# A change to a kernel

A Trainium2 kernel in raw Bass. Each change is traced through the code before it is run; then its result is given, and at the end why.

## The inputs

The reference program's inputs, by name, type and shape:

~~~text
L0_attn_x: float32 [2, 1024, 128]
L0_attn_wq: float32 [16, 64, 128]
L0_attn_wk: float32 [16, 64, 128]
L0_attn_wv: float32 [16, 64, 128]
L0_attn_wo: float32 [128, 1024]
L0_ffn_Wqkv: float32 [6, 128, 3072]
L0_ffn_q_scale: float32 [6, 64]
L0_ffn_k_scale: float32 [6, 64]
L0_ffn_Wo: float32 [6, 1024, 128]
L0_ffn_ln_g: float32 [6, 128]
L0_ffn_ln_b: float32 [6, 128]
L0_ffn_W1: float32 [6, 128, 682]
L0_ffn_b1: float32 [6, 682]
L0_ffn_W2: float32 [6, 341, 128]
L0_ffn_b2: float32 [6, 128]
L1_attn_norm_w: float32 [128]
L1_attn_Wq: float32 [128, 1024]
L1_attn_Wkv: float32 [128, 2048]
L1_attn_Wo: float32 [1024, 128]
L1_attn_q_gamma: float32 [16, 64]
L1_attn_k_gamma: float32 [16, 64]
L1_ffn_router_w: float32 [16, 128]
L1_ffn_bias: float32 [16]
L1_ffn_gate_w: float32 [16, 128, 128]
L1_ffn_up_w: float32 [16, 128, 128]
L1_ffn_down_w: float32 [16, 128, 128]
L1_ffn_sh_gate_w: float32 [128, 256]
L1_ffn_sh_up_w: float32 [128, 256]
L1_ffn_sh_down_w: float32 [256, 128]
~~~

## The kernel

This version passes the check below. Parts that the changes do not touch are left out, as marked.

~~~python
from contextlib import ExitStack
import numpy as np
import concourse.bass as bass
from concourse import mybir
from concourse.alu_op_type import AluOpType as ALU
F32 = mybir.dt.float32
F32R = mybir.dt.float32r
BF16 = mybir.dt.bfloat16
ACT = mybir.ActivationFunctionType
AX = mybir.AxisListType
P = 128
B, S, D = 2, 1024, 128
N = B * S
NT = N // P
H, DH = 16, 64
PAIRS = H // 2
LAYERS = 6
WIN = 32
# ... lines 19 to 21 left out
CH = 512
NCH = N // CH
E, F = 16, 128
NE = E + 2
GROUPS, TOP_GROUPS, TOP_K, ROUTE_SCALE = 4, 2, 4, 2.5
LN_EPS = 1e-5
# ... lines 28 to 32 left out
START = 4
def spread(ap, axis, n):
    a = ap.unsqueeze(axis)
    shape = list(a.shape)
    shape[axis] = n
    return a.broadcast_to(shape)
class Chain:
    def __init__(self, engine, sem, start=0):
        self.engine, self.sem, self.start, self.count = engine, sem, start, 0
    def link(self, instruction):
        instruction.then_inc(self.sem, 1)
        self.count += 1
        self.engine.wait_ge(self.sem, self.start + self.count)
def start_semaphores(nc, stage, sems):
    with nc.sbuf_tensor(stage + "_scratch", [P, len(sems)], F32) as scratch, nc.Block() as block:
        @block.gpsimd
        def _(pool):
            for i, sem in enumerate(sems):
                nc.gpsimd.memset(scratch[:, i:i + 1], 0.0).then_inc(sem, START)
# ... lines 52 to 57 left out
def tensors(ctx, nc, prefix):
    def sb(name, shape, dt=F32):
        return ctx.enter_context(nc.sbuf_tensor(prefix + name, shape, dt))
    def ps(name, shape, dt=F32):
        return ctx.enter_context(nc.psum_tensor(prefix + name, shape, dt))
    def sem(name):
        return ctx.enter_context(nc.semaphore(prefix + name))
    return sb, ps, sem
def norm_statistics(nc, dve, link, x, stats, mv, count):
    for t in range(count):
        last = nc.vector.bn_stats(stats[:, t, :], x[:, t, :])
    link(last)
    for t in range(count):
# ... lines 71 to 76 stand in the diff
        mv = sb("mv", [P, NT, 2])
        veps = sb("veps", [P, NT])
        rstd = sb("rstd", [P, NT])
        xn = sb("xn", [P, NT, D])
# ... lines 81 to 100 stand in the diff
            nc.gpsimd.memset(m.ones[:, :], 1.0)
            for b in range(B):
# ... lines 103 to 143 stand in the diff
    UNITS = B * TB
    groups_of = [i % TB // 2 + 1 for i in range(UNITS)]
    owner = [o for n in groups_of for o in {1: "d", 2: "ad", 3: "add", 4: "adad"}[n]]
    NG = len(owner)
    chunks_of = [1 if i % TB < 4 else 2 for i in range(UNITS)]
# ... lines 149 to 151 left out
        return i // UNITS * NG + sum(groups_of[:i % UNITS]) + r
    def chunk(i, c=0):
        return i // UNITS * NCK + sum(chunks_of[:i % UNITS]) + c
    def by(engine, o):
# ... lines 156 to 164 stand in the diff
        prob = sb("prob", [P, 4, 2, S])
        probT = (sb("probT0", [P, 2, 4, CH]), sb("probT1", [P, 2, 8, CH]))
        OT = sb("OT", [P, CH])
        nmax = sb("nmax", [P, 2, 2, 2])
# ... lines 169 to 173 left out
        total = sb("total", [P, 2, 2])
        rinv = sb("rinv", [P, 2, 2])
        scale = sb("scale", [P, 2, 2, 2])
        psS = ps("psS", [P, 2, 2, BANK])
# ... lines 178 to 197 stand in the diff
            return START + 6 + g * UNITS + i
        def large(i):
            return i // TB * 4 + max(0, i % TB - 4)
        def width(i, c):
            keys = (i % TB + 1) * P
            return min(keys, CH) if c == 0 else keys - CH
        PIECES = {1: (0, 0), 2: (1, 0), 3: (0, 1), 5: (1, 1), 6: (2, 0), 7: (2, 1)}
        @block.sync
# ... lines 206 to 214 stand in the diff
                sp.wait_ge(pm_ps, use(g, 5))
                sp.dma_start(wo[:, :], d["a_wo"][bass.ds(g, 1)].rearrange("g f d -> (g f) d")).then_inc(wo_in, 16)
                sp.wait_ge(pm_ps, use(g, 8))
                load(wa, g + 1, wa_in)
            sp.wait_ge(wa_in, START + (PAIRS + 1) * 16)
            sp.wait_ge(wb_in, START + (PAIRS + 1) * 16)
            sp.wait_ge(wo_in, START + (PAIRS + 1) * 16)
        @block.tensor
        def _(pe):
            def scores(g, i, c):
                b, qi, n, s = i // TB % B, i % TB, width(i, c), chunk(i, c)
                pe.wait_ge(exp_done, START + g * 2 * NCK + 2 * (s - 1))
                if c == 0 and qi == 0:
                    pe.wait_ge(pm_out, use(g, i) - 5)
# ... lines 229 to 265 left out
            def project(n, w, b, x, c):
                pe.wait_ge(pm_out, n)
                cols = slice(b * S + c * CH, b * S + (c + 1) * CH)
                if x < 2:
                    nc.tensor.matmul(psM[:, :], w[:, x, :], m.xnT[:, cols], start=True, stop=True).then_inc(pm_ps, 1)
                else:
                    for j in range(4):
                        tokens = slice(b * S + c * CH + j * P, b * S + c * CH + (j + 1) * P)
                        last = nc.tensor.matmul(psM[:, j * P:(j + 1) * P], m.xnT[:, tokens], w[:, 2, :], start=True, stop=True)
                    last.then_inc(pm_ps, 1)
            def project_out(n, g, k):
                pe.wait_ge(pm_out, n)
                pe.wait_ge(ot_ready, START + 4 * g + k + 2)
                nc.tensor.matmul(psM[:, :], wo[:, :], OT[:, :], start=True, stop=True).then_inc(pm_ps, 1)
            pe.wait_ge(wb_in, START + 16)
# ... lines 281 to 286 stand in the diff
            for g in range(0, PAIRS):
                for i in range(UNITS):
                    qi, half = i % TB, i // TB
                    scores(g, i + 1, 0)
# ... lines 291 to 329 left out
        def _(act):
# ... lines 331 to 336 left out
            def values_out(n, b, c):
                act.wait_ge(pm_ps, n + 1)
                t = b * TB + 4 * c
                nc.scalar.activation(V[:, t:t + 4, :], psM[:, :].rearrange("p (t f) -> p t f", f=P), ACT.Copy)\
                    .then_inc(pm_out, 1)
            def exponentials(g, i, c):
                s, n = chunk(i, c), width(i, c)
                act.wait_ge(max_done, START + g * NCK + s + 1)
                if c == 0:
                    act.wait_ge(t_ps, START + TAIL + g * NG + group(i - 3))
                for e in range(2):
                    nc.scalar.activation(prob[:, i % 4, e, c * CH:c * CH + n], psS[:, s % 2, e, 0:n], ACT.Exp,
                                         bias=nmax[:, i % 2, c, e:e + 1], accum_out=rsum[:, i % 2, c, e:e + 1])\
                        .then_inc(exp_done, 1)
            def factors(g, i):
                act.wait_ge(diff_done, START + g * LARGE + large(i) + 1)
                nc.scalar.activation(factor[:, i % 2, :, :], diff[:, i % 2, :, :], ACT.Exp).then_inc(factor_done, 1)
            def heads_out(g, k):
# ... lines 355 to 363 stand in the diff
                    exponentials(g, i, 0)
                    if qi == 0:
                        values_out(use(g, i) - 1, half, 1)
# ... lines 367 to 380 left out
            for i in (-2, -1):
                for r in (0, 2):
                    copy_out(act, PAIRS, i, r, copy, ev_act)
            act.wait_ge(pv_ps, START + 4 * PAIRS + 1)
            act.wait_ge(pm_ps, use(PAIRS, 0) + 1)
            nc.scalar.activation(OT[:, :], psO[:, :], ACT.Copy).then_inc(ot_ready, 1)
        @block.gpsimd
        def _(pool):
            def normalise(g, i, c):
                n = width(i, c)
# ... lines 391 to 396 stand in the diff
                        normalise(g, i, c)
        @block.vector
        def _(dve):
            v = nc.vector
            def keys_out(n, b, c):
                dve.wait_ge(pm_ps, n + 1)
                v.tensor_copy(KT[:, b * S + c * CH:b * S + (c + 1) * CH], psM[:, :]).then_inc(pm_out, 1)
            def add_out(n, k):
                dve.wait_ge(pm_ps, n + 1)
                cols = slice(k % 4 * CH, (k % 4 + 1) * CH)
                v.tensor_tensor(m.branchT[:, cols], m.branchT[:, cols], psM[:, :], ALU.add).then_inc(pm_out, 1)
# ... lines 408 to 419 left out
            def scales(g, i):
                dve.wait_ge(exp_done, START + g * 2 * NCK + 2 * chunk(i + 1))
                dve.wait_ge(norm_done, START + g * NCK + chunk(i - 1))
                if chunks_of[i] == 1:
                    v.reciprocal(scale[:, i % 2, 0, :], rsum[:, i % 2, 0, :]).then_inc(scale_done, 1)
                    return
                u = START + g * 3 * LARGE + 3 * large(i)
                dve.wait_ge(factor_done, START + g * LARGE + large(i) + 1)
                v.tensor_tensor(parts[:, i % 2, :, :], factor[:, i % 2, :, :], rsum[:, i % 2, :, :], ALU.mult)\
                    .then_inc(sum_done, 1)
                dve.wait_ge(sum_done, u + 1)
                v.tensor_tensor(total[:, i % 2, :], parts[:, i % 2, 0, :], parts[:, i % 2, 1, :], ALU.add).then_inc(sum_done, 1)
                dve.wait_ge(sum_done, u + 2)
                v.reciprocal(rinv[:, i % 2, :], total[:, i % 2, :]).then_inc(sum_done, 1)
# ... lines 434 to 442 stand in the diff
                    if qi in (1, 5):
                        add_out(use(g, i) - 1, 2 * half - 2 + qi // 4)
                    elif qi in (3, 6):
                        keys_out(use(g, i) - 1, 1 - half, qi // 6)
                    for r in mine("d", i - 2, False):
                        copy_out(dve, g, i - 2, r, v.tensor_copy, ev_dve)
# ... lines 449 to 459 left out
class Turns:
# ... lines 461 to 464 left out
    def __init__(self):
        first = [(-1, name) for name in ("k0", "k1", "q0", "q1")]
# ... lines 467 to 471 left out
    def number(self, region, layer, n, name, whose):
        turns = self.regions[region]
        i = turns.index((n, name))
        return self.through(region, layer, i, whose)
# ... lines 476 to 482 left out
    def entering(self, region, layer, whose):
        return self.through(region, layer, -1, whose)
    def bank(self, region, n, name):
        return self.regions[region].index((n, name)) % 2
    def emptied(self, region, layer, n, name):
# ... lines 488 to 494 left out
        return who, self.entering(region, layer, who)
def windowed_layers(nc, m, d):
    W = H * DH
    Q, K = 0, 1
    T4 = CH // P
    turns = Turns()
# ... lines 501 to 516 stand in the diff
        ss = sb("ss", [P, 2, H])
        rn = sb("rn", [P, 2, H])
        hat = sb("hat", [P, 2, 2, W])
        QT = sb("QT", [P, PAIRS, P])
        win = sb("win", [P, 2, P // WIN, PAIRS * DH])
        prob = sb("prob", [P, PAIRS, 2, 2 * WIN])
        probT = sb("probT", [P, PAIRS, P])
        mx = sb("mx", [P, H])
# ... lines 525 to 527 left out
        OT = m.xnT[:, W:2 * W].rearrange("p (h t) -> p h t", t=P)
        fxT = sb("fxT", [P, CH])
        fx = sb("fx", [P, T4, D])
        hid = sb("hid", [P, NF, CH])
        stats = sb("stats", [P, T4, 6])
        mv = sb("mv", [P, T4, 2])
        veps = sb("veps", [P, T4])
        rstd = sb("rstd", [P, T4])
        shift = sb("shift", [P, T4])
        idle = sb("idle", [P, 1])
        psA = ps("psA", [P, W])
# ... lines 539 to 562 stand in the diff
            return n % NT // 8 * (S + 1) + n % NT % 8 * P
        def fat(c):
            return at(4 * c)
        def tile(layer, n):
            return START + layer * NT + n
        def chunk(layer, c):
            return START + layer * NCH + c
        @block.sync
        def _(sp):
            def load_raw(layer):
                sp.dma_start(w_raw[:, :], d["b_wqkv"][bass.ds(layer, 1)].rearrange("l d f -> (l d) f")).then_inc(raw_in, 16)
            def load_wo(layer):
                sp.dma_start(wo[:, :, :], d["b_wo"][bass.ds(layer, 1)].rearrange("l p h d -> (l p) h d")).then_inc(wo_in, 16)
            def load_ffn(layer):
                sp.dma_start(w1[:, :], d["b_w1"][bass.ds(layer, 1)].rearrange("l d f -> (l d) f")).then_inc(ffn_in, 16)
                sp.dma_start(w2[:, :, :], d["b_w2"][bass.ds(layer, 1)].rearrange("l p c d -> (l p) c d")).then_inc(ffn_in, 16)
                sp.dma_start(cols[:, :], d["b_cols"][bass.ds(layer, 1)].rearrange("l p c -> (l p) c")).then_inc(ffn_in, 16)
            def windows(layer, n):
                u = n % 2
                sp.wait_ge(v_ready, tile(layer, n) + 1)
                sp.wait_ge(o_ps, tile(layer, n) + 1)
                for e in range(2):
                    h = 64 * e
                    sp.dma_start(win[h:h + 32, u, 0, :], v[P - WIN:P, 1 - u, e, :]).then_inc(win_in[u], 16)
# ... lines 587 to 595 stand in the diff
                sp.wait_ge(w_split, START + 3 * layer + 3)
                load_raw(layer + 1)
                sp.wait_ge(table_done, START + 8 * layer + 8)
                sp.dma_start(m.rot_scale[:, :, :], d["rot_scale"][bass.ds(layer + 1, 1)].rearrange("l a f -> (l a f)")
                             .partition_broadcast(P).rearrange("p (a f) -> p a f", f=DH)).then_inc(scale_in, 16)
                for n in range(6, 22):
                    windows(layer, n)
                    if n == 17:
                        sp.wait_ge(tr_ps, turns.number("body", layer, 15, "w", "all"))
                        load_wo(layer + 1)
                sp.wait_ge(tr_dve, turns.number("body", layer, 19, "Y", "dve"))
                load_ffn(layer + 1)
            for n in range(6, NT):
                windows(LAYERS - 1, n)
# ... lines 610 to 616 stand in the diff
            sp.wait_ge(win_even, START + LAYERS * NT * 80)
            sp.wait_ge(win_odd, START + LAYERS * NT * 80)
        @block.tensor
        def _(pe):
            def project(layer, n, what):
                ps_, third, done = {"v": (psA, 2, v_ps), "k": (psB, 1, k_ps), "q": (psA, 0, q_ps)}[what]
                if what == "v":
                    pe.wait_ge(xs_ready, chunk(layer, n // 4) + 1)
                    pe.wait_ge(sq_done, START + 2 * (tile(layer, n) - START))
                    pe.wait_ge(rot_done, START + 2 * (tile(layer, n) - START))
# ... lines 627 to 777 left out
        def _(act):
# ... lines 779 to 785 left out
            def square(layer, n, what):
                x = "kq".index(what)
                act.wait_ge((k_ps, q_ps)[x], tile(layer, n) + 1)
                act.wait_ge(ss_done, START + 2 * (tile(layer, n) - START) + x - 1)
                nc.scalar.activation(sq[:, x, :], (psB, psA)[x][:, :], ACT.Square).then_inc(sq_done, 1)
            def out(region, layer, n, name, dst):
                act.wait_ge(tr_ps, turns.number(region, layer, n, name, "all"))
                nc.scalar.activation(dst, psC[:, turns.bank(region, n, name), :].rearrange("p (h t) -> p h t", t=P), ACT.Copy)\
                    .then_inc(tr_act, 1)
            def exponential(layer, n):
                act.wait_ge(sub_done, tile(layer, n) + 1)
                nc.scalar.activation(prob[:, :, :, :], prob[:, :, :, :], ACT.Exp, scale=QK_SCALE).then_inc(exp_done, 1)
            def halo(region, layer, n):
                scale = 0.0 if (n + 2) % (S // P) == 0 else 1.0
                act.wait_ge(tr_act, turns.number(region, layer, n, "k1", "act"))
                act.wait_ge(s_ps, tile(layer, n) + 1)
# ... lines 802 to 819 stand in the diff
                c = n // 4 - 1
                act.wait_ge(tr_dve, turns.number(region, layer, n - 1, "w", "dve") if n > 4
                            else turns.entering(region, layer, "dve"))
                a = fat(c)
                nc.scalar.activation(fxT[0:64, :], m.xb[0:64, a + 1:a + 1 + CH], ACT.Copy)
                nc.scalar.activation(fxT[64:P, :], m.xb[64:P, a:a + CH], ACT.Copy).then_inc(fxT_ready, 1)
            def ffn_tokens(region, layer, n):
                act.wait_ge(fstat_done, chunk(layer, n // 4 - 1))
                out(region, layer, n, "F", fx[:, :, :])
            def ffn_normalise(layer, n):
                act.wait_ge(fshift_done, chunk(layer, n // 4 - 1) + 1)
# ... lines 831 to 844 left out
            def slot(region, layer, n, project_next=True, scores_next=True, ffn=True, attend=True, shifted=True):
                f = n % 4 if ffn else None
                split = n == 13 and region == "body"
# ... lines 848 to 877 left out
                if attend:
                    for g in range(2):
                        out(region, layer, n, f"o{g}", OT[:, 4 * g:4 * g + 4, :])
# ... lines 881 to 884 left out
                if scores_next:
                    halo(region, layer, n)
                if f == 0:
# ... lines 888 to 897 stand in the diff
                square(0, n, "q")
            for g in range(2):
                out("first", 0, -1, f"k{g}", KT[:, 0, 4 * g:4 * g + 4, WIN:WIN + P])
            for g in range(2):
                out("first", 0, -1, f"q{g}", QT[:, 4 * g:4 * g + 4, :])
            halo("first", 0, -1)
# ... lines 904 to 913 left out
        def _(dve):
            def weights_lo(layer, what):
                dve.wait_ge(w_upper, START + 3 * layer + "vkq".index(what) + 1)
                third = slice("qkv".index(what) * W, ("qkv".index(what) + 1) * W)
                nc.vector.tensor_tensor(w_lo[:, third], w_raw[:, third], w_hi[:, third], ALU.subtract).then_inc(w_split, 1)
# ... lines 919 to 967 left out
            def residual(region, layer, n):
                entering = n == 3 and region != "first"
# ... lines 970 to 1005 left out
                nc.vector.scalar_tensor_tensor(out=m.xa[:, a:a + CH], in0=psC[:, turns.bank(region, n, "Y"), :], scalar=b2,
                                               in1=m.xb[:, a:a + CH], op0=ALU.add, op1=ALU.add).then_inc(tr_dve, 1)
            def slot(region, layer, n, project_next=True, scores_next=True, ffn=True, attend=True):
                f = n % 4 if ffn else None
                split = n == 13 and region == "body"
# ... lines 1011 to 1037 left out
                    ffn_out(region, layer, n)
                if project_next:
                    rotate(layer, n + 2, "q", "sin")
                    if split:
# ... lines 1042 to 1049 stand in the diff
                    rotate(0, n, what, "cos")
                    rotate(0, n, what, "sin")
            subtract_maximum("first", 0, 0)
            for n in range(4):
                slot("first", 0, n, ffn=False)
            for layer in range(0, LAYERS - 1):
# ... lines 1056 to 1061 left out
        def _(pool):
            def chain(layer, n):
                return START + 4 + 6 * (tile(layer, n) - START + 1)
            def add(layer, n, what):
# ... lines 1066 to 1084 left out
            def shifted_lo(layer, c, count):
                pool.wait_ge(pchain, count)
                pool.wait_ge(xs_upper, chunk(layer, c) + 1)
                a, u = fat(c), c % 2
                nc.gpsimd.tensor_tensor(xs_lo[0:64, u, :], m.xa[0:64, a + 1:a + 1 + CH], xs_hi[0:64, u, :], ALU.subtract)
                nc.gpsimd.tensor_tensor(xs_lo[64:P, u, :], m.xa[64:P, a:a + CH], xs_hi[64:P, u, :], ALU.subtract)\
                    .then_inc(xs_ready, 1)
                pool.wait_ge(xs_ready, chunk(layer, c) + 1)
# ... lines 1093 to 1097 left out
            def slot(region, layer, n, project_next=True, scores_next=True, ffn=True, shifted=True):
# ... lines 1099 to 1114 left out
                if f == 0:
                    pool.wait_ge(fstat_done, chunk(layer, n // 4 - 1) + 1)
                    nc.gpsimd.tensor_tensor(rstd[:, :], veps[:, :], m.minus_half[:, 0:T4], ALU.pow).then_inc(frstd_done, 1)
                if project_next:
                    power(layer, n + 2, "k", count + 4)
                    clamp(layer, n + 2, "q")
                    if n >= 0:
                        pool.wait_ge(tr_ps, turns.number(region, layer, n - 1, "k1", "all") if inside
                                     else turns.entering(region, layer, "all") - 5)
# ... lines 1124 to 1131 stand in the diff
            clamp(0, 0, "q")
            normed(0, 0, "k", START + 3)
            for n in range(-1, 4):
                slot("first", 0, n, ffn=False, shifted=False)
            for layer in range(0, LAYERS - 1):
# ... lines 1137 to 1141 left out
def second_norm(nc, m, d):
    with ExitStack() as ctx:
        sb, ps, sem = tensors(ctx, nc, "n1_")
        stats = sb("stats", [P, NT, 6])
        mv = sb("mv", [P, NT, 2])
        eps_sum = sb("eps_sum", [P, NT])
        rstd = sb("rstd", [P, NT])
# ... lines 1149 to 1172 left out
        in_, dchain, x_ps, x_ready, stat_done, pow_done, xn_ready, n_ps, n_ready, logits_ps, score_done = map(sem, names)
        block = ctx.enter_context(nc.Block())
        T4 = CH // P
        @block.sync
        def _(sp):
            sp.dma_start(router_w[:, :], d["router_w"]).then_inc(in_, 16)
            sp.dma_start(bias[:, :], d["router_bias"].partition_broadcast(P)).then_inc(in_, 16)
            sp.dma_start(norm_w[:, :], d["c_norm_w"]).then_inc(in_, 16)
            sp.wait_ge(in_, 48)
        @block.tensor
        def _(pe):
            pe.wait_ge(dchain, 1)
            for t in range(NT):
                nc.tensor.transpose(psX[:, t // 4, (t % 4) * P:(t % 4 + 1) * P],
                                    m.branchT[:, t * P:(t + 1) * P], m.ident[:, :]).then_inc(x_ps, 1)
            for i in range(2 * NCH):
                src = (xn, xr)[i // NCH]
                pe.wait_ge(xn_ready, i // NCH + 1)
                if i >= 2:
                    pe.wait_ge(n_ready, i - 1)
                for j in range(T4):
                    last = nc.tensor.transpose(psN[:, i % 2, j * P:(j + 1) * P], src[:, (i % NCH) * T4 + j, :],
                                               m.ident[:, :])
                last.then_inc(n_ps, 1)
            pe.wait_ge(n_ready, NCH)
            pe.wait_ge(in_, 48)
            for t in range(NT):
                last = nc.tensor.matmul(psL[:, t, :], m.xnT[:, t * P:(t + 1) * P], router_w[:, :], start=True, stop=True)
            last.then_inc(logits_ps, 1)
        @block.scalar
        def _(act):
            act.wait_ge(in_, 48)
            for i in range(2 * NCH):
                act.wait_ge(n_ps, i + 1)
                cols = slice((i % NCH) * CH, (i % NCH + 1) * CH)
                if i < NCH:
                    nc.scalar.activation(m.xnT[:, cols], psN[:, i % 2, :], ACT.Copy).then_inc(n_ready, 1)
                else:
                    nc.scalar.activation(m.xrT[:, cols], psN[:, i % 2, :], ACT.Copy, scale=norm_w[:, 0:1])\
                        .then_inc(n_ready, 1)
            act.wait_ge(logits_ps, 1)
            nc.scalar.activation(score[:, :, :], psL[:, :, :], ACT.Sigmoid).then_inc(score_done, 1)
        @block.gpsimd
        def _(pool):
            for i, out in enumerate((rstd, rrms)):
                pool.wait_ge(stat_done, i + 1)
                nc.gpsimd.tensor_tensor(out[:, :], eps_sum[:, :], m.minus_half[:, 0:NT], ALU.pow).then_inc(pow_done, 1)
        @block.vector
        def _(dve):
            chain = Chain(dve, dchain)
# ... lines 1223 to 1287 left out
def capped_attention(nc, m, d):
    TB = S // P
    QW = S // 2
# ... lines 1291 to 1295 left out
    with ExitStack() as ctx:
        sb, ps, sem = tensors(ctx, nc, "c_")
# ... lines 1298 to 1301 left out
        wo = sb("wo", [P, D])
        qk = sb("qk", [P, NT, 2 * P])
        V = sb("V", [P, NT, P])
# ... lines 1305 to 1310 left out
        prob = sb("prob", [P, 2, 2, 2, QW])
# ... lines 1312 to 1315 left out
        OT = sb("OT", [P, QW])
# ... lines 1317 to 1324 left out
        with nc.Block() as block:
            @block.vector
            def _(dve):
                nc.vector.memset(acc[:, 1, :, :], 1.0)
                nc.vector.memset(heads[:, :], 0.0)
        block = ctx.enter_context(nc.Block())
# ... lines 1331 to 1335 left out
        def _(sp):
            sp.dma_start(gamma[:, :, :], d["c_gamma"].rearrange("a p x -> p a x")).then_inc(g_in, 16)
            sp.dma_start(w[:, :], d["c_wqkv"][0].rearrange("d x f -> d (x f)")).then_inc(w_in, 16)
            sp.dma_start(wo[:, :], d["c_wo"][0]).then_inc(wo_in, 16)
            for g in range(0, PAIRS):
                sp.wait_ge(pp_ps, use(g, 0, 8))
                sp.dma_start(wo[:, :], d["c_wo"][bass.ds(g, 1)].rearrange("g f d -> (g f) d")).then_inc(wo_in, 16)
                sp.wait_ge(pp_ps, use(g, 0, 8))
                sp.dma_start(w[:, :], d["c_wqkv"][bass.ds(g + 1, 1)].rearrange("g d x f -> (g d) (x f)"))\
                    .then_inc(w_in, 16)
            sp.wait_ge(g_in, START + 16)
            sp.wait_ge(w_in, START + (PAIRS + 1) * 16)
            sp.wait_ge(wo_in, START + (PAIRS + 1) * 16)
        @block.tensor
        def _(pe):
# ... lines 1351 to 1463 left out
        def _(act):
            for g in range(0, PAIRS):
                for i in range(SLOTS):
                    act.wait_ge(s_ps, START + g * SLOTS + i + 1)
                    act.wait_ge(pv_ps, START + g * SLOTS + i - 1)
                    act.wait_ge(pair_done, START + g * SLOTS + i - 1)
                    nc.scalar.activation(prob[:, i % 2, :, :, :], psS[:, :, :, :], ACT.Tanh, scale=1.0 / SOFTCLAMP)\
                        .then_inc(tanh_done, 1)
                    act.wait_ge(tanh_done, START + g * SLOTS + i + 1)
                    nc.scalar.activation(prob[:, i % 2, :, :, :], prob[:, i % 2, :, :, :], ACT.Exp,
                                         scale=SOFTCLAMP * DH ** -0.5).then_inc(exp_done, 1)
        @block.gpsimd
        def _(pool):
# ... lines 1477 to 1528 left out
        def _(dve):
# ... lines 1530 to 1626 left out
def experts(nc, m, d, out):
    with ExitStack() as ctx:
        sb, ps, sem = tensors(ctx, nc, "e_")
# ... lines 1630 to 1632 left out
        w_hi = sb("w_hi", [D, 2, 2, F], F32R)
        w_lo = sb("w_lo", [D, 2, 2, F], F32R)
# ... lines 1635 to 1646 left out
        block = ctx.enter_context(nc.Block())
        PER = 2 * NCH
        @block.sync
        def _(sp):
            def load(i, u):
                e = 2 * i + u
                sp.dma_start(w_gu[:, u, :, :], d["e_gate_up"][bass.ds(e, 1)].rearrange("e d x f -> (e d) x f"))\
                    .then_inc(w_in[u], 16)
                sp.dma_start(w_down[:, u, :], d["e_down"][bass.ds(e, 1)].rearrange("e f d -> (e f) d"))\
                    .then_inc(w_in[u], 16)
            load(0, 0)
            load(0, 1)
            for i in range(1, NE // 2):
                for u in range(2):
                    sp.wait_ge(y_ps, START + PER * i + NCH * (u - 1))
                    load(i, u)
            rows = out.rearrange("(t p) d -> p t d", p=P)
            for c in range(NCH):
                sp.wait_ge(y_done, START + (NE - 1) * NCH + c + 1)
                sp.dma_start(rows[:, 4 * c:4 * c + 4, :], m.x[:, 4 * c:4 * c + 4, :]).then_inc(out_done, 16)
            sp.wait_ge(out_done, START + NCH * 16)
        @block.tensor
        def _(pe):
            def gate_up(i, c):
# ... lines 1671 to 1677 left out
                for x, dst in enumerate((psG, psU)):
                    tokens = slice((c % NCH) * CH, (c % NCH + 1) * CH)
# ... lines 1680 to 1696 left out
        def _(act):
# ... lines 1698 to 1711 left out
            for c in range(NCH):
                tokens = slice(c * CH, (c + 1) * CH)
# ... lines 1714 to 1718 left out
        def _(pool):
            def lower_weights(e, u):
                pool.wait_ge(w_upper, START + e + 1)
                nc.gpsimd.tensor_tensor(w_lo[:, u, :, :], w_gu[:, u, :, :], w_hi[:, u, :, :], ALU.subtract)\
                    .then_inc(w_split, 1)
            for i in range(0, NE // 2):
                for u in range(2):
                    lower_weights(2 * i + u, u)
        @block.vector
        def _(dve):
            v = nc.vector
            def add(i, c):
# ... lines 1731 to 1737 left out
            for c in range(NCH):
                tokens = slice(c * CH, (c + 1) * CH)
# ... lines 1740 to 1755 left out
def persistent(ctx, nc):
    sb, _, _ = tensors(ctx, nc, "")
    m = Memory()
    m.x = sb("x", [P, NT, D])
    m.xnT = sb("xnT", [P, N])
    m.xa = sb("xaT", [P, B * (1 + S)])
    m.xb = sb("xbT", [P, B * (1 + S)])
    m.branchT = sb("branchT", [P, N])
    m.ident = sb("ident", [P, P])
# ... lines 1765 to 1768 left out
    m.minus_half = sb("minus_half", [P, 4 * NT])
    m.rot_base = sb("rot_base", [P, S // P, 4, DH])
    m.rot_scale = sb("rot_scale", [P, 4, DH])
    m.rot = sb("rot", [P, S // P, 4, DH])
# ... lines 1773 to 1785 left out
    half = np.arange(0, DH, 2, dtype=np.float32)
# ... lines 1787 to 1800 left out
def laid_out(i):
# ... lines 1802 to 1805 left out
    qkv = [f[f"L0_attn_w{n}"].reshape(PAIRS, P, D).transpose(0, 2, 1) for n in "qkv"]
    qkv = np.stack(qkv, axis=2)
# ... lines 1808 to 1832 left out
    def halves(w):
        return w.reshape(D, 2, F).transpose(1, 0, 2)
    a["e_gate_up"] = np.stack([np.concatenate([f["L1_ffn_gate_w"], halves(f["L1_ffn_sh_gate_w"])]),
                               np.concatenate([f["L1_ffn_up_w"], halves(f["L1_ffn_sh_up_w"])])], axis=2)
# ... lines 1837 to 1848 stand in the diff
def kernel(**inputs):
    import concourse.bacc as bacc
    from concourse.bass_utils import run_bass_kernel_spmd
# ... lines 1852 to 1859 left out
~~~

## The check

Each version is built for the chip and then run in the instruction-level simulator with its race detector on. The run must end, and the outputs must be finite and agree with the reference within bounds. A version can fail by a data race, a semaphore race, a deadlock, NaN or inf, wrong values, a read of memory that it has not written, or a refusal by the build. The simulator fills memory that was never written with NaN and refuses most reads of bytes that still belong to an earlier tile. The race detector takes semaphore waits and drains, with what follows from them, as order. Queue order serves between TensorE's matmuls and transposes, except in the row-tile case below; on another engine it does not order a compute instruction's write after an earlier compute instruction's read, whatever the distance. It also counts as data races, when nothing orders them, two engines on one PSUM bank and 32-partition quadrant, reads included; two matmuls from different row tiles of one tiling mode into one bank and quadrant; and two Pool instructions in which different Q7 cores both read or both write the same 16 partitions, the cores being counted from each operand's start partition. A wait on an engine's compute instruction covers its earlier compute instructions. Most reads of SBUF or PSUM bytes last written under another tensor's name are refused, padding included.

## Change 1, to the kernel above

~~~diff
--- before.py
+++ after.py
@@ -71,6 +71,7 @@
         last = nc.vector.bn_aggr(mv[:, t, :], stats[:, t, :])
     link(last)
 def load_and_norm(nc, m, d):
+    HT = NT // 2
     with ExitStack() as ctx:
         sb, ps, sem = tensors(ctx, nc, "n0_")
         stats = sb("stats", [P, NT, 6])
@@ -81,20 +82,24 @@
         causal = sb("causal", [P, P])
         band = sb("band", [P, NT, 2 * WIN])
         psT = ps("psT", [P, 4, BANK])
-        x_in, const_in, pow_in, ready, dchain, rstd_ready, xn_ready, xnT_ps = map(sem, (
-            "x_in", "const_in", "pow_in", "ready", "dchain", "rstd_ready", "xn_ready", "xnT_ps"))
+        x_first, x_second, ident_in, const_in, ready, dchain, veps_ready, rstd_ready, xn_ready, xnT_ps = map(sem, (
+            "x_first", "x_second", "ident_in", "const_in", "ready", "dchain", "veps_ready", "rstd_ready", "xn_ready",
+            "xnT_ps"))
         xT_ready, zeros = sem("xT_ready"), sem("zeros")
         block = ctx.enter_context(nc.Block())
         @block.sync
         def _(sp):
-            sp.dma_start(m.x[:, :, :], d["x"].rearrange("(t p) d -> p t d", p=P)).then_inc(x_in, 16)
-            sp.dma_start(m.ident[:, :], d["ident"]).then_inc(const_in, 16)
+            tokens = d["x"].rearrange("(t p) d -> p t d", p=P)
+            sp.dma_start(m.x[:, 0:HT, :], tokens[:, 0:HT, :]).then_inc(x_first, 16)
+            sp.dma_start(m.x[:, HT:NT, :], tokens[:, HT:NT, :]).then_inc(x_second, 16)
+            sp.dma_start(m.ident[:, :], d["ident"]).then_inc(ident_in, 16)
             sp.dma_start(causal[:, :], d["causal"]).then_inc(const_in, 16)
             sp.dma_start(band[:, :, :], d["band"]).then_inc(const_in, 16)
-            sp.dma_start(m.rot_base[:, :, :, :], d["rot_base"]).then_inc(const_in, 16)
-            sp.dma_start(m.rot_scale[:, :, :], d["rot_scale"][0].partition_broadcast(P)).then_inc(const_in, 16)
-            sp.wait_ge(const_in, 5 * 16)
-            sp.wait_ge(x_in, 16)
+            sp.dma_start(m.a_wb[:, :, :], d["a_wqkv"][0]).then_inc(m.wb_in, 16)
+            sp.dma_start(m.a_wa[:, :, :], d["a_wqkv"][0]).then_inc(m.wa_in, 16)
+            sp.dma_start(m.a_wo[:, :], d["a_wo"][0]).then_inc(m.wo_in, 16)
+            sp.dma_start(m.rot_base[:, :, :, :], d["rot_base"]).then_inc(m.rot_in, 16)
+            sp.dma_start(m.rot_scale[:, :, :], d["rot_scale"][0].partition_broadcast(P)).then_inc(m.rot_in, 16)
         @block.gpsimd
         def _(pool):
             nc.gpsimd.memset(m.minus_half[:, :], -0.5).then_inc(ready, 1)
@@ -103,41 +108,47 @@
                 nc.gpsimd.memset(m.xa[:, b * (S + 1):b * (S + 1) + 1], 0.0)
                 nc.gpsimd.memset(m.xb[:, b * (S + 1):b * (S + 1) + 1], 0.0)
             nc.gpsimd.memset(m.branchT[:, :], 0.0).then_inc(zeros, 1)
-            pool.wait_ge(const_in, 5 * 16)
-            nc.gpsimd.tensor_tensor(m.rot[:, :, :, :], m.rot_base[:, :, :, :], spread(m.rot_scale[:, :, :], 1, S // P),
-                                    ALU.mult).then_inc(zeros, 1)
-            pool.wait_ge(dchain, 3)
             pool.wait_ge(ready, 1)
-            nc.gpsimd.tensor_tensor(rstd[:, :], veps[:, :], m.minus_half[:, 0:NT], ALU.pow).then_inc(rstd_ready, 1)
+            for h in range(2):
+                half = slice(h * HT, (h + 1) * HT)
+                pool.wait_ge(veps_ready, h + 1)
+                nc.gpsimd.tensor_tensor(rstd[:, half], veps[:, half], m.minus_half[:, 0:HT], ALU.pow).then_inc(rstd_ready, 1)
         @block.vector
         def _(dve):
             chain = Chain(dve, dchain)
-            dve.wait_ge(x_in, 16)
-            norm_statistics(nc, dve, chain.link, m.x, stats, mv, NT)
-            chain.link(nc.vector.tensor_scalar(veps[:, :], mv[:, :, 1], LN_EPS, None, ALU.add))
-            dve.wait_ge(rstd_ready, 1)
+            def statistics(h):
+                half = slice(h * HT, (h + 1) * HT)
+                norm_statistics(nc, dve, chain.link, m.x[:, half, :], stats[:, half, :], mv[:, half, :], HT)
+                nc.vector.tensor_scalar(veps[:, half], mv[:, half, 1], LN_EPS, None, ALU.add).then_inc(veps_ready, 1)
+            dve.wait_ge(x_first, 16)
+            statistics(0)
+            dve.wait_ge(x_second, 16)
+            statistics(1)
             for t in range(NT):
+                if t % HT == 0:
+                    dve.wait_ge(rstd_ready, t // HT + 1)
                 nc.vector.tensor_scalar(xn[:, t, :], m.x[:, t, :], mv[:, t, 0:1], rstd[:, t:t + 1],
                                         ALU.subtract, ALU.mult).then_inc(xn_ready, 1)
         @block.tensor
         def _(pe):
-            pe.wait_ge(const_in, 5 * 16)
+            pe.wait_ge(ident_in, 16)
             for t in range(NT):
                 pe.wait_ge(xn_ready, t + 1)
                 nc.tensor.transpose(psT[:, t // 4, (t % 4) * P:(t % 4 + 1) * P], xn[:, t, :],
                                     m.ident[:, :]).then_inc(xnT_ps, 1)
         @block.scalar
         def _(act):
-            act.wait_ge(const_in, 5 * 16)
+            act.wait_ge(ident_in, 16)
             nc.scalar.activation(m.identb[:, :], m.ident[:, :], ACT.Copy).then_inc(xT_ready, 1)
+            act.wait_ge(const_in, 2 * 16)
             nc.scalar.activation(m.causal[:, :], causal[:, :], ACT.Copy).then_inc(xT_ready, 1)
             nc.scalar.activation(m.band[:, :, :], band[:, :, :], ACT.Copy).then_inc(xT_ready, 1)
             for c in range(NCH):
                 act.wait_ge(xnT_ps, 4 * (c + 1))
                 first = c * CH + c * CH // S + 1
+                nc.scalar.activation(m.xnT[:, c * CH:(c + 1) * CH], psT[:, c, :], ACT.Copy)\
+                    .then_inc(xT_ready, 1)
                 nc.scalar.activation(m.xa[:, first:first + CH], psT[:, c, :], ACT.Copy)\
-                    .then_inc(xT_ready, 1)
-                nc.scalar.activation(m.xnT[:, c * CH:(c + 1) * CH], psT[:, c, :], ACT.Copy)\
                     .then_inc(xT_ready, 1)
 def causal_attention(nc, m, d):
     TB = S // P
@@ -156,9 +167,7 @@
         return o // NG * owner.count(engine) + owner[:o % NG].count(engine)
     with ExitStack() as ctx:
         sb, ps, sem = tensors(ctx, nc, "a0_")
-        wa = sb("wa", [P, 3, P])
-        wb = sb("wb", [P, 3, P])
-        wo = sb("wo", [P, D])
+        wa, wb, wo = m.a_wa, m.a_wb, m.a_wo
         QT = sb("QT", [P, N])
         KT = sb("KT", [P, N])
         V = sb("V", [P, NT, P])
@@ -178,20 +187,16 @@
         psT = ps("psT", [P, 2, BANK])
         psO = ps("psO", [P, BANK])
         psM = ps("psM", [P, BANK])
-        names = ("wa_in wb_in wo_in s_ps max_done least_done diff_done exp_done factor_done sum_done scale_done norm_done "
-                 "t_ps ev_act ev_dve pv_ps ot_ready pm_ps pm_out").split()
-        (wa_in, wb_in, wo_in, s_ps, max_done, least_done, diff_done, exp_done, factor_done, sum_done, scale_done,
-         norm_done, t_ps, ev_act, ev_dve, pv_ps, ot_ready, pm_ps, pm_out) = sems = [sem(name) for name in names]
-        start_semaphores(nc, "a0", sems)
-        with nc.Block() as block:
-            @block.vector
-            def _(dve):
-                nc.vector.memset(V[:, TB:NT, :], 0.0)
-                nc.vector.memset(OT[:, :], 0.0)
-            @block.gpsimd
-            def _(pool):
-                nc.gpsimd.memset(probT[1][:, :, :, :], 0.0)
-                nc.gpsimd.memset(prob[:, 2:4, :, :], 0.0)
+        names = ("s_ps max_done least_done diff_done exp_done factor_done sum_done scale_done norm_done "
+                 "t_ps ev_act ev_dve pv_ps ot_ready pm_ps pm_out zeroed cleared rot_done").split()
+        (s_ps, max_done, least_done, diff_done, exp_done, factor_done, sum_done, scale_done,
+         norm_done, t_ps, ev_act, ev_dve, pv_ps, ot_ready, pm_ps, pm_out, zeroed, cleared,
+         rot_done) = sems = [sem(name) for name in names]
+        wa_in, wb_in, wo_in = m.wa_in, m.wb_in, m.wo_in
+        start_semaphores(nc, "a0", sems + [wa_in, wb_in, wo_in])
+        W = H * DH
+        raw = {"q": m.x[:, 0:NT // 2, :].rearrange("p t d -> p (t d)"),
+               "k": m.x[:, NT // 2:NT, :].rearrange("p t d -> p (t d)"), "v": m.xb[:, 1:1 + W]}
         block = ctx.enter_context(nc.Block())
         LARGE = UNITS // 2
         def use(g, i):
@@ -206,9 +211,9 @@
         def _(sp):
             def load(dst, g, done):
                 sp.dma_start(dst[:, :, :], d["a_wqkv"][bass.ds(g, 1)].rearrange("g d x f -> (g d) x f")).then_inc(done, 16)
-            load(wb, 0, wb_in)
-            load(wa, 0, wa_in)
-            sp.dma_start(wo[:, :], d["a_wo"][0]).then_inc(wo_in, 16)
+            for what in "vkq":
+                third = slice("qkv".index(what) * W, ("qkv".index(what) + 1) * W)
+                sp.dma_start(raw[what], d["b_wqkv"][0][:, third]).then_inc(m.raw_in, 16)
             for g in range(0, PAIRS):
                 sp.wait_ge(pm_ps, use(g, 0))
                 load(wb, g + 1, wb_in)
@@ -281,6 +286,8 @@
             for u, x in enumerate((1, 2, 3, 5, 6, 7)):
                 project(START + u, wb, 0, *PIECES[x])
             pe.wait_ge(pm_out, START + 2)
+            pe.wait_ge(zeroed, START + 2)
+            pe.wait_ge(cleared, START + 2)
             for r in range(2):
                 transposes(0, -2, r)
             scores(0, 0, 0)
@@ -355,9 +362,22 @@
                 act.wait_ge(pv_ps, START + 4 * g + k + 2)
                 act.wait_ge(pm_ps, use(g, 4 * (k + 1)) + 1)
                 nc.scalar.activation(OT[:, :], psO[:, :], ACT.Copy).then_inc(ot_ready, 1)
+            def weights_hi(what):
+                third = slice("qkv".index(what) * W, ("qkv".index(what) + 1) * W)
+                nc.scalar.activation(m.w_hi[:, third], raw[what], ACT.Copy).then_inc(m.w_upper, 1)
+            def shifted_hi(c):
+                a = c * CH
+                nc.scalar.activation(m.xs_hi[0:64, c, :], m.xa[0:64, a + 1:a + 1 + CH], ACT.Copy)
+                nc.scalar.activation(m.xs_hi[64:P, c, :], m.xa[64:P, a:a + CH], ACT.Copy).then_inc(m.xs_upper, 1)
+            shifted_hi(0)
             queries_out(START, 0, 0)
+            shifted_hi(1)
             queries_out(START + 2, 0, 1)
+            act.wait_ge(m.raw_in, 3 * 16)
+            weights_hi("v")
+            weights_hi("k")
             values_out(START + 4, 0, 0)
+            weights_hi("q")
             for g in range(0, PAIRS):
                 for i in range(UNITS):
                     qi, half = i % TB, i // TB
@@ -391,6 +411,21 @@
                 pool.wait_ge(scale_done, START + g * UNITS + i + 1)
                 nc.gpsimd.tensor_tensor(prob[:, i % 4, :, c * CH:c * CH + n], prob[:, i % 4, :, c * CH:c * CH + n],
                                         spread(scale[:, i % 2, c, :], 2, n), ALU.mult).then_inc(norm_done, 1)
+            def shifted_lo(c):
+                a = c * CH
+                pool.wait_ge(m.xs_upper, c + 1)
+                pool.wait_ge(zeroed, START + 2)
+                nc.gpsimd.tensor_tensor(m.xs_lo[0:64, c, :], m.xa[0:64, a + 1:a + 1 + CH], m.xs_hi[0:64, c, :], ALU.subtract)
+                nc.gpsimd.tensor_tensor(m.xs_lo[64:P, c, :], m.xa[64:P, a:a + CH], m.xs_hi[64:P, c, :], ALU.subtract)\
+                    .then_inc(m.xs_ready, 1)
+                pool.wait_ge(m.xs_ready, c + 1)
+            nc.gpsimd.memset(prob[:, 2:4, :, :], 0.0).then_inc(zeroed, 1)
+            nc.gpsimd.memset(probT[1][:, :, :, :], 0.0).then_inc(zeroed, 1)
+            for c in range(2):
+                shifted_lo(c)
+            pool.wait_ge(m.rot_in, 2 * 16)
+            nc.gpsimd.tensor_tensor(m.rot[:, :, :, :], m.rot_base[:, :, :, :], spread(m.rot_scale[:, :, :], 1, S // P),
+                                    ALU.mult).then_inc(rot_done, 1)
             for g in range(0, PAIRS):
                 for i in range(UNITS):
                     for c in range(chunks_of[i]):
@@ -434,9 +469,17 @@
                 dve.wait_ge(sum_done, u + 3)
                 v.tensor_tensor(scale[:, i % 2, :, :], factor[:, i % 2, :, :], spread(rinv[:, i % 2, :], 1, 2), ALU.mult)\
                     .then_inc(scale_done, 1)
+            def weights_lo(what):
+                dve.wait_ge(m.w_upper, "vkq".index(what) + 1)
+                third = slice("qkv".index(what) * W, ("qkv".index(what) + 1) * W)
+                v.tensor_tensor(m.w_lo[:, third], raw[what], m.w_hi[:, third], ALU.subtract).then_inc(m.w_split, 1)
+            v.memset(V[:, TB:NT, :], 0.0).then_inc(cleared, 1)
+            v.memset(OT[:, :], 0.0).then_inc(cleared, 1)
             keys_out(START + 1, 0, 0)
             keys_out(START + 3, 0, 1)
             maximum(0, 0, 0)
+            for what in "vkq":
+                weights_lo(what)
             for g in range(0, PAIRS):
                 for i in range(UNITS):
                     qi, half = i % TB, i // TB
@@ -501,16 +544,13 @@
     with ExitStack() as ctx:
         sb, ps, sem = tensors(ctx, nc, "b_")
         w_raw = sb("w_raw", [P, 3 * W])
-        w_hi = sb("w_hi", [P, 3 * W], F32R)
-        w_lo = sb("w_lo", [P, 3 * W], F32R)
+        w_hi, w_lo, xs_hi, xs_lo = m.w_hi, m.w_lo, m.xs_hi, m.xs_lo
         wo = sb("wo", [P, PAIRS, D])
         w1 = sb("w1", [P, 2 * FFN_IN])
         w2 = sb("w2", [P, NF, D])
         cols = sb("cols", [P, 3 + 2 * NF])
         KT = sb("KT", [P, 2, PAIRS, WIN + P])
         v = sb("v", [P, 2, 2, PAIRS * DH])
-        xs_hi = sb("xs_hi", [P, 2, CH], F32R)
-        xs_lo = sb("xs_lo", [P, 2, CH], F32R)
         sq = m.x[:, :, :].rearrange("p t d -> p (t d)").rearrange("p (x w) -> p x w", x=2)
         t1 = sb("t1", [P, 2, W])
         t2 = sb("t2", [P, 2, W])
@@ -539,24 +579,17 @@
         psB = ps("psB", [P, W])
         psC = ps("psC", [P, 2, BANK])
         psD = ps("psD", [P, W])
-        names = ("x_in raw_in wo_in ffn_in scale_in w_upper w_split xs_upper xs_ready v_ps k_ps q_ps sq_done rot_done ss_done "
+        names = ("x_in wo_in ffn_in scale_in v_ps k_ps q_ps sq_done rot_done ss_done "
                  "khat_done v_ready win_even win_odd tr_ps tr_act tr_dve s_ps max_done sub_done exp_done sums_done sum_done "
                  "o_ps norm_done halo_done pchain fxT_ready fstat_done frstd_done fshift_done fx_ready table_done "
                  "fchain").split()
-        (x_in, raw_in, wo_in, ffn_in, scale_in, w_upper, w_split, xs_upper, xs_ready, v_ps, k_ps, q_ps, sq_done, rot_done, ss_done,
+        (x_in, wo_in, ffn_in, scale_in, v_ps, k_ps, q_ps, sq_done, rot_done, ss_done,
          khat_done, v_ready, win_even, win_odd, tr_ps, tr_act, tr_dve, s_ps, max_done, sub_done, exp_done, sums_done, sum_done,
          o_ps, norm_done, halo_done, pchain, fxT_ready, fstat_done, frstd_done, fshift_done, fx_ready, table_done,
          fchain) = sems = [sem(name) for name in names]
         win_in = (win_even, win_odd)
-        start_semaphores(nc, "b", sems)
-        with nc.Block() as block:
-            @block.vector
-            def _(dve):
-                nc.vector.memset(KT[:, :, :, :], 0.0).then_inc(o_ps, 1)
-                nc.vector.memset(v[:, :, :, :], 0.0).then_inc(o_ps, 1)
-            @block.gpsimd
-            def _(pool):
-                nc.gpsimd.memset(veps[:, :], LN_EPS).then_inc(table_done, S // P)
+        raw_in, w_upper, w_split, xs_upper, xs_ready = early = (m.raw_in, m.w_upper, m.w_split, m.xs_upper, m.xs_ready)
+        start_semaphores(nc, "b", sems + list(early))
         block = ctx.enter_context(nc.Block())
         ln_g, ln_b, b2 = (cols[:, i:i + 1] for i in range(3))
         def at(n):
@@ -587,9 +620,8 @@
                     sp.dma_start(win[h + 32:h + 64, u, 0, :], v[0:WIN, u, e, :]).then_inc(win_in[u], 16)
                     for w in range(1, P // WIN):
                         sp.dma_start(win[h:h + 64, u, w, :], v[WIN * (w - 1):WIN * (w + 1), u, e, :]).then_inc(win_in[u], 16)
-            load_raw(0)
+            load_wo(0)
             load_ffn(0)
-            load_wo(0)
             for n in range(6):
                 windows(0, n)
             for layer in range(0, LAYERS - 1):
@@ -610,7 +642,7 @@
             sp.wait_ge(ss_done, START + 2 * LAYERS * NT)
             sp.dma_start(m.x[:, :, :], d["x"].rearrange("(t p) d -> p t d", p=P)).then_inc(x_in, 16)
             sp.wait_ge(x_in, START + 16)
-            sp.wait_ge(raw_in, START + LAYERS * 16)
+            sp.wait_ge(raw_in, START + 32 + LAYERS * 16)
             sp.wait_ge(wo_in, START + LAYERS * 16)
             sp.wait_ge(ffn_in, START + LAYERS * 48)
             sp.wait_ge(scale_in, START + (LAYERS - 1) * 16)
@@ -802,18 +834,17 @@
                 nc.scalar.activation(KT[:, n % 2, :, 0:WIN], KT[:, (n + 1) % 2, :, P:P + WIN], ACT.Copy, scale=scale)\
                     .then_inc(halo_done, 1)
             def shifted_hi(region, layer, c):
-                if region is not None:
-                    if region != "first":
-                        n = 4 * c - 6
-                        act.wait_ge(tr_dve, turns.number(region, layer, n - 3, "Y", "dve") if n > 6
-                                    else turns.entering(region, layer, "dve"))
-                    act.wait_ge(q_ps, tile(layer, 4 * c - 4))
-                    act.wait_ge(xs_ready, chunk(layer, c) - 1)
+                if region != "first":
+                    n = 4 * c - 6
+                    act.wait_ge(tr_dve, turns.number(region, layer, n - 3, "Y", "dve") if n > 6
+                                else turns.entering(region, layer, "dve"))
+                act.wait_ge(q_ps, tile(layer, 4 * c - 4))
+                act.wait_ge(xs_ready, chunk(layer, c) - 1)
                 a, u = fat(c), c % 2
                 nc.scalar.activation(xs_hi[0:64, u, :], m.xa[0:64, a + 1:a + 1 + CH], ACT.Copy)
                 nc.scalar.activation(xs_hi[64:P, u, :], m.xa[64:P, a:a + CH], ACT.Copy).then_inc(xs_upper, 1)
             def weights_hi(layer, what, n=None):
-                act.wait_ge(raw_in, START + 16 * layer + 16)
+                act.wait_ge(raw_in, START + 32 + 16 * layer + 16)
                 third = slice("qkv".index(what) * W, ("qkv".index(what) + 1) * W)
                 nc.scalar.activation(w_hi[:, third], w_raw[:, third], ACT.Copy).then_inc(w_upper, 1)
             def ffn_shift(region, layer, n):
@@ -888,10 +919,7 @@
                     ffn_back(region, layer, n)
                 if scores_next:
                     exponential(layer, n + 1)
-            for what in "vkq":
-                weights_hi(0, what)
-            for c in range(2):
-                shifted_hi(None, 0, c)
+            act.wait_ge(o_ps, START + 2)
             for n in range(2):
                 value_out(0, n)
                 square(0, n, "k")
@@ -1042,8 +1070,8 @@
                         weights_lo(layer + 1, "q")
                 if scores_next:
                     subtract_maximum(region, layer, n + 1)
-            for what in "vkq":
-                weights_lo(0, what)
+            nc.vector.memset(v[:, 1, :, :], 0.0).then_inc(o_ps, 1)
+            nc.vector.memset(KT[:, 0, :, 0:WIN], 0.0).then_inc(o_ps, 1)
             for n in range(2):
                 for what in "kq":
                     norms(0, n, what)
@@ -1124,8 +1152,7 @@
                     normed(layer, n + 2, "k", count + 5)
                 if 7 <= n < 15 and region == "body":
                     table(layer + 1, n - 7)
-            for c in range(2):
-                shifted_lo(0, c, START)
+            nc.gpsimd.memset(veps[:, :], LN_EPS).then_inc(table_done, S // P)
             add(0, 0, "k")
             clamp(0, 0, "k")
             power(0, 0, "k", START + 2)
@@ -1837,12 +1864,29 @@
     a["e_down"] = np.concatenate([f["L1_ffn_down_w"], f["L1_ffn_sh_down_w"].reshape(2, F, D)])
     a.update(shape_constants())
     return {k: np.ascontiguousarray(v) for k, v in a.items()}
+def first_weights(ctx, nc, m):
+    sb, _, sem = tensors(ctx, nc, "a0_")
+    m.a_wa = sb("wa", [P, 3, P])
+    m.a_wb = sb("wb", [P, 3, P])
+    m.a_wo = sb("wo", [P, D])
+    m.wa_in, m.wb_in, m.wo_in, m.rot_in = map(sem, ("wa_in", "wb_in", "wo_in", "rot_in"))
+def local_weights(ctx, nc, m):
+    sb, _, sem = tensors(ctx, nc, "b_")
+    m.w_hi = sb("w_hi", [P, 3 * H * DH], F32R)
+    m.w_lo = sb("w_lo", [P, 3 * H * DH], F32R)
+    m.xs_hi = sb("xs_hi", [P, 2, CH], F32R)
+    m.xs_lo = sb("xs_lo", [P, 2, CH], F32R)
+    m.raw_in, m.w_upper, m.w_split, m.xs_upper, m.xs_ready = map(sem, ("raw_in", "w_upper", "w_split", "xs_upper", "xs_ready"))
 def build(nc, d, out):
     with ExitStack() as ctx:
         m = persistent(ctx, nc)
-        load_and_norm(nc, m, d)
-        causal_attention(nc, m, d)
-        windowed_layers(nc, m, d)
+        with ExitStack() as local:
+            local_weights(local, nc, m)
+            with ExitStack() as first:
+                first_weights(first, nc, m)
+                load_and_norm(nc, m, d)
+                causal_attention(nc, m, d)
+            windowed_layers(nc, m, d)
         second_norm(nc, m, d)
         capped_attention(nc, m, d)
         experts(nc, m, d, out)
~~~

### Trace

1. Hunks in order.
 - load_and_norm: x loads in two halves (x_first, x_second). ident has its own semaphore. Loads of a_wb, a_wa, a_wo, rot_base and rot_scale start here. sp's closing waits go. Statistics, veps, rstd and xn run in halves of HT=8. The xnT and xa copies swap.
 - causal_attention: wa, wb, wo and their semaphores come from m. The zeroing block goes inline with zeroed and cleared. raw aliases m.x and m.xb. shifted_hi/lo and weights_hi/lo of layer 0, and the rot product, move here.
 - windowed_layers: w_hi, w_lo, xs_hi, xs_lo and five semaphores come from m. The zeroing block goes, with o_ps and table_done increments made inline. load_raw(0) goes, and raw_in counts gain 32.
 - build: two nested stacks.

2. Norm halves. `dve.wait_ge(x_first, 16)` covers x tiles 0..7, and x_second covers 8..15. `link(last)` follows bn_stats and bn_aggr, so veps reads landed mv. Pool waits `veps_ready, h + 1` and, for minus_half, `ready, 1`. xn at t=0 waits rstd_ready 1, and at t=8 waits 2. Operand shapes are [P,8] on both sides of the pow. Closed.

3. Constants. PE and ACT wait ident_in 16. ACT waits const_in 32, which is the causal and band loads together. rot_in is incremented twice and Pool waits 32 before the rot product. The full count of both DMAs is required, as the Trainium skill's DMA page demands. xa columns 0 and 1025 are Pool's; the copies start at 1, 513, 1026 and 1538, so no byte is shared.

4. Weight loads in flight across `start_semaphores(nc, "a0", sems + [wa_in, wb_in, wo_in])`. Can a wait be met by the wrong increments? `pe.wait_ge(wb_in, START + 16)` asks 20. The only increments before it are the DMA's 16 and Pool's 4, so both are needed. `load(wb, g + 1, wb_in)` comes after `pm_ps, use(g, 0)`, hence after PE's use. The end counts START+9*16 match one early load plus eight. Lines 52 to 57, after the memset of start_semaphores, are left out. If an engine there waits for START, wb_in could reach 4 through the DMA, and this stays a residual risk. The printed waits are unambiguous.

5. raw targets. m.x was last read by DVE in load_and_norm, a finished block; m.x is reloaded near the end from d["x"]. `m.xb[:, 1:1 + W]` is columns 1..1024, while the zero columns are 0 and 1025, so the zeros survive. load_and_norm wrote nothing else in xb. Each raw view is [128,1024], as is `d["b_wqkv"][0][:, third]`. ACT waits raw_in 48, all three loads. DVE's weights_lo waits w_upper 1, 2, 3, which follows that wait, so its raw read is ordered too.

6. Does the prologue deadlock? PE's six projections use one bank psM, and projection u waits pm_out START+u. ACT does shifted_hi(0), queries_out(START), shifted_hi(1), queries_out(START+2), raw_in, weights_hi v and k, then values_out(START+4). The raw loads are sp's first instructions with no wait, so values_out is reached and projection 5 proceeds. DVE clears V and OT first, then keys_out START+1 and START+3, then maximum, then weights_lo. weights_hi("q") needs nothing from DVE. Pool's memsets need nothing. No cycle.

7. zeroed and cleared. PE waits START+2 on both before transposes(0,-2). prob slots 2 and 3 are read by transposes of i=-2 and -1, after the wait. ACT's exponentials depend on max_done, hence on scores, which PE issues after that wait, so the write of prob slot 2 at i=2 follows the memset. probT[1] evacuations follow t_ps from those transposes. V tiles 8..15 are evacuated only for projections that PE issues later. OT is cleared before any pv matmul. Each semaphore is in sems and is started. Closed.

8. Pool cores. The [64:P] subtraction counts its cores from partition 64, so the next full-width instruction would use other cores there. `pool.wait_ge(m.xs_ready, c + 1)` ends each shifted_lo, and the wait covers the [0:64] instruction as well. `pool.wait_ge(zeroed, START + 2)` separates the preceding memsets. The halves c=0 and c=1 use slots 0 and 1. Their xa windows start at 0 and 512, equal to fat(0) and fat(1).

9. Counts carried into the windowed stage. At its start raw_in=48, w_upper=3, w_split=3, xs_upper=2 and xs_ready=2; each gains 4. So w_split is START+3 and xs_ready START+2, the values the old prologue produced. raw_in is START+48; layer 1 waits START+32+16+16=START+64, after load_raw(1) adds 16. The last wait START+128 is 48+5*16. The raw_in total is right. These semaphores have no increments in flight then: raw_in was awaited and the others come from engines.

10. o_ps inline. DVE raises it with the memset of v[:,1], then with KT[:,0,:,0:WIN]. windows(0,0) waits START+1 and reads v slot 1: exactly the first memset. Could PE's increment come first? PE's o result needs DVE's later subtract_maximum, so no. ACT's `act.wait_ge(o_ps, START + 2)` orders value_out into v slot 1 and the KT writes after both memsets.

11. The smaller KT memset. Tile 0 reads KT slot 0, columns 0..159: 0..31 zeroed, 32..159 from out k0 and k1. halo(-1) fills slot 1 columns 0..31 from slot 0 columns 128..159, waiting tr_act k1. halo(0) rewrites slot 0 after s_ps START+1. ACT's copies follow the o_ps wait, so PE's order after those copies carries the zeros. v slot 0, whose memset is gone, is tile 0's own slot; value_out's body is left out, so full coverage rests on that.

12. table_done and veps. Pool's memset gives START+8 before any Pool table() call. sp waits START+8 for layer 0, which is right. DVE's later veps writes follow waits on later Pool instructions such as the chain. m.rot was completed before the earlier block closed.

13. SBUF in the attention stage. Persistent printed tensors: 5*8192 (x, xnT, branchT, rot_base, rot) + 2*8200 + 512 + 1024 + 256 = 59152. Attention: prob 32768, probT 16384+32768, QT, KT, V 24576, OT 2048 = 108544; wa, wb, wo 3584. New w_hi, w_lo, xs_hi, xs_lo: 2*12288+2*4096 = 32768. Sum 204048 against about 212992 usable. Left out are identb, causal, band and ones (at fp32 about 5632) among others, plus small statistics: near 210000. It fits narrowly, unless an unseen persistent tensor of several KiB exists; the total cannot be fully formed.

14. Forecast. No printed wait fails and no cycle appears. The riskiest new access is the raw load over m.x and m.xb, closed by `act.wait_ge(m.raw_in, 3 * 16)` and weights_lo's w_upper wait. Residual risks are the start-up wait on semaphores with DMAs in flight and the tight SBUF total. The version is expected to pass.

Verdict before the run: it passes the check (chance of passing: 69 in 100).

### Result

The version passed the check.

## Why change 1 passed

A near version failed with a semaphore race:

~~~text
SemaphoreRace: Pool (I-5428) waits for semaphore $137 a0_zeroed >= 6, which can be met by Pool (I-5424) (incremented it to 5), Pool (I-5425) (incremented it to 6) and also by DVE (I-5824) (incremented it to 7), DVE (I-5825) (incremented it to 8): on hardware the wait may pass after either.
~~~

From that version to this one:

~~~diff
--- before.py
+++ after.py
@@ -189,7 +189,8 @@
         psM = ps("psM", [P, BANK])
         names = ("s_ps max_done least_done diff_done exp_done factor_done sum_done scale_done norm_done "
-                 "t_ps ev_act ev_dve pv_ps ot_ready pm_ps pm_out zeroed rot_done").split()
+                 "t_ps ev_act ev_dve pv_ps ot_ready pm_ps pm_out zeroed cleared rot_done").split()
         (s_ps, max_done, least_done, diff_done, exp_done, factor_done, sum_done, scale_done,
-         norm_done, t_ps, ev_act, ev_dve, pv_ps, ot_ready, pm_ps, pm_out, zeroed, rot_done) = sems = [sem(name) for name in names]
+         norm_done, t_ps, ev_act, ev_dve, pv_ps, ot_ready, pm_ps, pm_out, zeroed, cleared,
+         rot_done) = sems = [sem(name) for name in names]
         wa_in, wb_in, wo_in = m.wa_in, m.wb_in, m.wo_in
         start_semaphores(nc, "a0", sems + [wa_in, wb_in, wo_in])
@@ -286,5 +287,6 @@
                 project(START + u, wb, 0, *PIECES[x])
             pe.wait_ge(pm_out, START + 2)
-            pe.wait_ge(zeroed, START + 4)
+            pe.wait_ge(zeroed, START + 2)
+            pe.wait_ge(cleared, START + 2)
             for r in range(2):
                 transposes(0, -2, r)
@@ -413,5 +415,5 @@
                 a = c * CH
                 pool.wait_ge(m.xs_upper, c + 1)
-                pool.wait_ge(zeroed, START + 2 + c)
+                pool.wait_ge(zeroed, START + 2)
                 nc.gpsimd.tensor_tensor(m.xs_lo[0:64, c, :], m.xa[0:64, a + 1:a + 1 + CH], m.xs_hi[0:64, c, :], ALU.subtract)
                 nc.gpsimd.tensor_tensor(m.xs_lo[64:P, c, :], m.xa[64:P, a:a + CH], m.xs_hi[64:P, c, :], ALU.subtract)\
@@ -472,6 +474,6 @@
                 third = slice("qkv".index(what) * W, ("qkv".index(what) + 1) * W)
                 v.tensor_tensor(m.w_lo[:, third], raw[what], m.w_hi[:, third], ALU.subtract).then_inc(m.w_split, 1)
-            v.memset(V[:, TB:NT, :], 0.0).then_inc(zeroed, 1)
-            v.memset(OT[:, :], 0.0).then_inc(zeroed, 1)
+            v.memset(V[:, TB:NT, :], 0.0).then_inc(cleared, 1)
+            v.memset(OT[:, :], 0.0).then_inc(cleared, 1)
             keys_out(START + 1, 0, 0)
             keys_out(START + 3, 0, 1)
@@ -1070,5 +1072,5 @@
                     subtract_maximum(region, layer, n + 1)
             nc.vector.memset(v[:, 1, :, :], 0.0).then_inc(o_ps, 1)
-            nc.vector.memset(KT[:, 1, :, P:P + WIN], 0.0).then_inc(o_ps, 1)
+            nc.vector.memset(KT[:, 0, :, 0:WIN], 0.0).then_inc(o_ps, 1)
             for n in range(2):
                 for what in "kq":
~~~

The place most easily broken is Pool's `pool.wait_ge(zeroed, START + 2)`, before subtractions on `[0:64]` and `[64:P]` that follow two full-width Pool memsets. START is 4, so the wait asks for 6. Here only those two memsets raise `zeroed`, to 5 and 6, so 6 means that both have finished.

In the near version DVE's memsets of V and OT also raised `zeroed`, while Pool waited `START + 2 + c`. The message names this: 6 can be met by Pool's I-5424 and I-5425, and also by DVE's I-5824 and I-5825. Nothing orders the two engines there, so the count cannot tell whose memsets have landed. `.then_inc(cleared, 1)` moves DVE's pair to a semaphore of its own, and PE now waits `START + 2` on each. The diff also moves the KT memset from slot 1, columns 128..159, to slot 0, columns 0..31; that line does not touch `zeroed`, and the message says nothing of it.

The check lists a semaphore race as a failure, and the message says what it is: a wait that different increments can meet. The wait itself matters because, with cores counted from the operand's start partition, `[64:P]` puts other Q7 cores on partitions that the full-width memsets wrote. That an early pass would overlap them on a chip is likely, not run.

The trace in hindsight. The forecast was right. Steps 7 and 8 decided it: they place the `zeroed` and `cleared` waits, and step 8 gives the reason for Pool's wait. Neither counts which engines raise `zeroed`, which is the exact point of the near failure, and step 14 ranks the raw load riskiest instead.

Step 4's doubt about the start-up waits (left-out lines) is settled for the check. So is step 13's: 204048 recounts correctly, and the build found room. Step 11 rests on the left-out body of `value_out`.

To carry over. When zeroing blocks become inline memsets on two engines, list for each wait every instruction that can raise its semaphore to that count; two engines need a semaphore each, a wait for the total or an added order wherever an increment that a wait does not count can stand in for one that it counts and is ordered neither after that wait nor after the increments that it counts.
